# A change to a kernel

A Trainium2 kernel in raw Bass. Each change is traced through the code before it is run; then its result is given, and at the end why.

## The inputs

From the reference program:

~~~python
kernel_name = 'mk_adaln_ffn_d2_seqx_r4_59dd1c'
~~~

The reference program's inputs, by name, type and shape:

~~~text
x: float32 [8, 256, 512]
itok_Bx257_0_4111: int32 [8, 257]
itok_B_37_3939: int32 [8]
itok_B_0_6: int32 [8]
L0_cond_Wq: float32 [512, 512]
L0_cond_Wk: float32 [256, 512]
L0_cond_Wv: float32 [256, 512]
L0_cond_Wo: float32 [512, 512]
L0_cond_q_norm_scale: float32 [64]
L0_cond_k_norm_scale: float32 [64]
L0_cond_k_blocks: float32 [4112, 4, 16, 64]
L0_cond_v_blocks: float32 [4112, 4, 16, 64]
L0_ffn_gate_w: float32 [8, 512]
L0_ffn_W: float32 [512, 512]
L0_ffn_atoms: float32 [64, 4096]
L0_ffn_expert_atom_weights: float32 [8, 64]
L0_ffn_importance: float32 [8, 4096]
L0_ffn_mask_idx: int32 [4096]
L1_cond_W: float32 [512, 512]
L1_cond_A: float32 [8, 16, 512]
L1_cond_Bm: float32 [8, 512, 16]
L1_cond_scalings: float32 [8]
L1_ffn_gate_w: float32 [512, 8]
L1_ffn_fc1_w: float32 [8, 512, 512]
L1_ffn_fc1_b: float32 [8, 512]
L1_ffn_fc2_w: float32 [8, 512, 512]
L1_ffn_fc2_b: float32 [8, 512]
L1_ffn_alpha: float32 [8]
~~~

## The kernel

This version passes the check below. Parts that the changes do not touch are left out, as marked.

~~~python
import numpy as np
import concourse.bass as bass
from concourse import mybir
from contextlib import ExitStack
F32 = mybir.dt.float32
BF16 = mybir.dt.bfloat16
I32 = mybir.dt.int32
ALU = mybir.AluOpType
ACT = mybir.ActivationFunctionType
AX = mybir.AxisListType.X
P = 128
NB, T, D = 8, 256, 512
N = NB * T
NT = N // P
KC = D // P
NH, NG, HD = 8, 4, 64
BLK, NBLK = 16, 257
NPHYS = 16 * NBLK
SEQ = BLK * NBLK
WIN = 256
NJ = 2 * WIN
NC = NJ // P
KW = WIN + P
# ... lines 24 to 28 left out
NE = 8
# ... lines 30 to 34 left out
MW = 3
RANK = 16
BIG = 1e30
NQK = NH + NG
QK = NQK * HD
HEADS = (0, 2, 1, 3, 4, 6, 5, 7)
def words(region, off, dims, dt=F32, parts=P):
# ... lines 42 to 46 left out
        return a
# ... lines 48 to 54 stand in the diff
            return ctx.enter_context(nc.sbuf_tensor(name, shape, dt))
# ... lines 56 to 100 left out
        mask = words(R2, 8960, [2, KW])
        key_bias = words(R2, 9728, [2, KW])
# ... lines 103 to 109 left out
        a_rows = words(R3, 0, [NT, D])
# ... lines 111 to 116 left out
        fc1 = words(R2, 0, [KC, NE, D])
        fc2 = words(R1, 0, [KC, NE, D])
        b1_bc = words(R4, 0, [NE, D])
# ... lines 120 to 125 left out
        w1_t = words(R3, 5376, [KC, D])
        lora_a = words(R3, 7424, [KC, P])
        lora_b = sb("lora_b", [P, D])
        x2_rows = words(R4, 0, [NT, D])
# ... lines 130 to 133 left out
        band = sb("band", [P, KW], BF16)
        jrow = sb("jrow", [P, NJ], BF16)
        gate0 = sb("gate0", [P, KC, NE])
        gate1 = sb("gate1", [P, KC, NE])
        wo_g = sb("wo_g", [P, KC, NE])
        w1_g = sb("w1_g", [P, KC, NE])
        b_g = sb("b_g", [P, NE])
        lens_i = sb("lens_i", [P, NB], I32)
# ... lines 142 to 147 stand in the diff
        alpha_bc = sb("alpha_bc", [P, NE])
# ... lines 149 to 194 left out
        meta = sb("meta", [P, 2, NT, MW])
# ... lines 196 to 206 left out
        slot_i = sb("slot_i", [P, 2, NT], I32)
# ... lines 208 to 213 left out
        ps = ctx.enter_context(nc.psum_tensor("ps", [P, 8, 512], F32))
# ... lines 215 to 223 left out
        S = {}
# ... lines 225 to 231 stand in the diff
                     "l_in l_tx l_xt l_mm l_ye l_st k_in k_tx k_xt k_m1 k_hb k_hg k_th k_ht k_m2 k_ye k_yb k_st "
                     "c_in c_x1 c_tx c_xt c_xa c_xe c_h c_x2 c_g c_lg c_st").split():
            S2[name] = sem2(name)
        S4 = {name: [sem(f"{name}_{i}") for i in range(4)] for name in ("x_in", "qkv", "a1", "p1p")}
# ... lines 236 to 250 stand in the diff
                    out[x] = (bk, base[bk] + n[bk])
                    n[bk] += 1
            return out
        def periods(eng, period):
            period(0, "first", 0, 0)
            with eng.Fori(0, NB // 2 - 1) as i:
                period(2 * i + 1, "mid", 1, i)
# ... lines 258 to 261 left out
        def _(sp):
            for dst, src in (
# ... lines 264 to 267 left out
                sp.dma_start(dst, src).then_inc(S["rope_d"], 16)
            for dst, src in (
# ... lines 270 to 275 left out
                sp.dma_start(dst, src).then_inc(S["p0_dma"], 16)
            sp.wait_ge(S["w_qkv"], 16)
            for dst, src in (
# ... lines 279 to 281 left out
                sp.dma_start(dst, src).then_inc(S["sparse_d"], 16)
            chunked = "(k p) n -> p k n"
# ... lines 284 to 300 left out
            def zero_rows(b):
                sp.dma_start(xz[:, b], zero[:, 0:2 * D].unsqueeze(1).broadcast_to([P, NE, 2 * D])).then_inc(S["zrows"], 16)
# ... lines 303 to 313 left out
            sp.dma_start(w_o, d["wo_t"].rearrange(chunked, p=P)).then_inc(S["att_w"], 16)
# ... lines 315 to 320 stand in the diff
            sp.dma_start(q_in, qb_v[:, 1, :, :]).then_inc(S["q_ld"], 16)
            zero_rows(1)
            whole = "(p a) n -> p (a n)"
            sp.dma_start(d["acc0"].rearrange(whole, p=P), d["x"].rearrange(whole, p=P)).then_inc(S["acc_z"], 16)
# ... lines 325 to 337 stand in the diff
                    sp.dma_start(meta_in[:, s, :], meta_d[bass.ds(row, P), :]).then_inc(meta_load, 16)
                def rows_of(t):
                    return [sp.value_load(row_i[0:1, bass.ds(t + s, 1)], min_val=0, max_val=ROWS - P) for s in range(2)]
# ... lines 341 to 346 stand in the diff
                with sp.Fori(0, NTILE // 2 - 1) as i:
                    rows = rows_of(2 * i + 2)
                    for s in range(2):
                        sp.wait_ge(read[s], i + 1)
                        fetch(rows[s], s)
                    sp.wait_ge(meta_read, i + 1)
# ... lines 353 to 369 stand in the diff
            out_v = d["out"].rearrange("(t p) n -> p t n", p=P)
# ... lines 371 to 373 left out
            for s in range(2):
# ... lines 375 to 401 stand in the diff
                pass
        @block.gpsimd
        def _(po):
            po.iota(iot[:, 0:32], [[1, 32]], base=0, channel_multiplier=0)
            po.iota(iot[:, 32:33], [[0, 1]], base=0, channel_multiplier=1)
            po.iota(tile_ii[:], [[1, NTILE]], base=0, channel_multiplier=0)
# ... lines 408 to 420 left out
            po.memset(band[:], 0.0)
            po.drain()
            po.affine_select(out=tri[:], in_=tri[:], compare_op=ALU.is_gt, fill=0.0, base=0,
# ... lines 424 to 433 stand in the diff
            po.tensor_tensor(eq_low, eq_all, low[:].unsqueeze(1).broadcast_to([P, ST, P]), ALU.mult).then_inc(S["eql"], 1)
            def old_rows(b):
                for c in range(2):
                    col = c * NB + b
                    po.indirect_dma_start(out=kv[b % 2][:, c, :], out_offset=None, in_=d["kv_pool"],
                                          in_offset=bass.IndirectOffsetOnAxis(ap=old_idx[:, col:col + 1], axis=0)
                                          ).then_inc(S2["kvc"][b % 2], 16)
            def new_rows(b):
                for c in (2, 3):
                    col = c * NB + b
                    po.indirect_dma_start(out=kv[b % 2][:, c, :], out_offset=None, in_=d["new_kv"],
                                          in_offset=bass.IndirectOffsetOnAxis(ap=new_idx[:, col:col + 1], axis=0)
                                          ).then_inc(S2["kvd"][b % 2], 16)
                po.wait_ge(S2["kvc"][b % 2], 32 * (b // 2 + 1))
                for c in range(2):
                    col = c * NB + b
# ... lines 450 to 467 stand in the diff
                po.wait_ge(S2["p1w"][s], 32 * (NT // 2))
            for b in range(2):
                new_rows(b)
            po.wait_ge(S["cell_ok"], 1)
            po.wait_ge(S["zdone"], 16 * 11)
            mst = d["m_buf"][0:CELLS, :].rearrange("(k p r) e -> p k (r e)", k=KC, p=P)
            for b in range(NB):
# ... lines 475 to 478 left out
                if b < NB // 2:
                    for t in range(b * ST // 4, (b + 1) * ST // 4):
                        if t:
                            po.wait_ge(S["mscat"], 16 * t)
                        po.indirect_dma_start(out=d["m_buf"],
                                              out_offset=bass.IndirectOffsetOnAxis(ap=cell_i[:, t:t + 1], axis=0),
                                              in_=tot[:, t, :], in_offset=None, compute_op=ALU.add
                                              ).then_inc(S["mscat"], 16)
                if b == NB // 2 - 1:
                    po.wait_ge(S["mscat"], 16 * ST)
                    po.wait_ge(S["att_w"], 32)
                    po.wait_ge(S["tot_p"], 1)
# ... lines 491 to 497 stand in the diff
                        if m == 2 * KC - 2:
                            po.wait_ge(S["zrows"], 16 * (NB + 1))
                        po.wait_ge(S["mstage"], 16 * (m + 1))
                        po.tensor_tensor(m_w[:, k, :, r:r + 256], stage.rearrange("p (r e) -> p e r", e=NE),
                                         w0_t[:, k, r:r + 256].unsqueeze(1).broadcast_to([P, NE, 256]), ALU.add
                                         ).then_inc(S["m_done"], 1)
                        if m + 1 < 2 * KC:
                            m += 1
                            po.wait_ge(S["m_done"], m)
# ... lines 507 to 513 stand in the diff
                    if t and sums[0] is sums[1]:
# ... lines 515 to 518 left out
                    po.indirect_dma_start(out=sums[s],
                                          out_offset=bass.IndirectOffsetOnAxis(ap=tok_i[:, s:s + 1], axis=0),
                                          in_=y_sb[s], in_offset=None, bounds_check=N - 1, oob_is_err=False,
                                          compute_op=ALU.add).then_inc(stored[s], 16)
# ... lines 523 to 529 stand in the diff
            for s in range(2):
                po.wait_ge(S2["k_st"][s], 16 * (NTILE // 2))
        @block.tensor
        def _(pe):
            def chunks(out, lhs, rhs, first=True, last=True):
                for k in range(KC):
# ... lines 536 to 567 left out
            pe.wait_ge(S["wgt_ok"], 1)
# ... lines 569 to 574 stand in the diff
                    b, n = banks[qt]
                    wait(pe, bc[b], n)
                    turn4(ps[:, b, :], q_in[:, qt, :]).then_inc(bk[b], 1)
            def turn_k(s, banks):
                for p in range(2):
                    b, n = banks[p]
                    wait(pe, bc[b], n)
                    for c in range(NC):
                        m = pe.transpose(ps[:, b, c * P:(c + 1) * P], kv[s][:, c, p * P:(p + 1) * P], ident[:])
                    m.then_inc(bk[b], 1)
            def dots(B, u, s):
                qt, h = u // NH, HEADS[u % NH]
                g = h // 2
                base, p, jj = 64 * (g % 2), g // 2, (g // 2) * 2 + h % 2
                wait(pe, S["s_mx"], 16 * B + u - 1)
                pe.matmul(ps[:, 2 + u % 2, 0:KW], q_t[s][base:base + 64, jj, qt * P:(qt + 1) * P],
                          k_t[s][base:base + 64, p, qt * P:qt * P + KW], start=True, stop=True).then_inc(S["s_dot"], 1)
# ... lines 592 to 597 left out
            def mix(B, u, s):
                qt, h = u // NH, HEADS[u % NH]
                wait(pe, S["s_pe"], 16 * B + u + 1)
                if u % NH == 0:
                    wait(pe, S["s_norm"], 2 * B + qt - 1)
# ... lines 603 to 606 left out
            def tail(at, x, norms):
                b, n = at["o" + x]
                wait(pe, S["s_norm"], norms)
                wait(pe, bc[b], n)
                turn4(ps[:, b, :], o_sb).then_inc(bk[b], 1)
            def project(at, x):
                b, n = at["a" + x]
                wait(pe, bc[0], at["o" + x][1] + 1)
                wait(pe, bc[b], n)
                chunks(ps[:, b, :], lambda k: o_t[:, k, :], lambda k: w_o[:, k, :]).then_inc(bk[b], 1)
                b, n = at["g" + x]
                chunks(ps[:, b, 0:NE], lambda k: o_t[:, k, :], lambda k: wo_g[:, k, :]).then_inc(bk[b], 1)
            def count(at, n):
                b, m = at["rt"]
                wait(pe, S["r_sel"], n)
                wait(pe, bc[b], m)
                sel = selb16[:].rearrange("p t e -> p (t e)")
                pe.matmul(ps[:, b, 0:2 * NE], tri[:], sel, start=True, stop=True)
                pe.matmul(ps[:, b, 2 * NE:4 * NE], ones[:], sel, start=True, stop=True).then_inc(bk[b], 1)
            def period(B, kind, s, i):
# ... lines 627 to 634 stand in the diff
                    if u >= 3 or kind != "first":
                        mix(B if u >= 3 else B - 1, (u - 3) % 16, s if u >= 3 else 1 - s)
                    if u == 4 and "o1" in at:
                        tail(at, "1", 2 * B)
                    if u == 5 and "a1" in at:
                        project(at, "1")
# ... lines 641 to 647 stand in the diff
                        turn_k(1 - s, (at["k0"], at["k1"]))
# ... lines 649 to 656 left out
            pe.wait_ge(S["att_w"], 32)
            pe.wait_ge(S["cell_ok"], 1)
# ... lines 659 to 664 left out
            at = uses(NB, "after")
# ... lines 666 to 671 stand in the diff
                pe.wait_ge(load[s], 16 * i + 16)
                wait(pe, done[s], i)
                turn4(ps[:, s, :], xs_in[s]).then_inc(turned[s], 1)
            def layer0(i, more):
                es = [pe.value_load(ex_i[0:1, bass.ds(2 * i + s, 1)], min_val=0, max_val=NE - 1) for s in range(2)]
# ... lines 677 to 688 left out
            pe.wait_ge(S["w5"], 48)
# ... lines 690 to 693 left out
            def count1(n):
                wait(pe, S["r_sel"], NB + n)
# ... lines 696 to 698 left out
                pe.matmul(ps[:, 7, 64 + 2 * NE:64 + 4 * NE], ones[:], sel, start=True, stop=True).then_inc(S["c_rt"], 1)
            def linear(i, first, more):
                for s in range(2):
                    pe.wait_ge(S2["c_xt"][s], i + 1)
                    wait(pe, S2["c_xe"][s], i)
                    chunks(ps[:, 2 + s, 0:P], lambda k: lora_a[:, k, :], lambda k: x1_t[s][:, k, :]).then_inc(S2["c_xa"][s], 1)
                for s in range(2):
# ... lines 706 to 710 left out
                    pe.matmul(ps[:, 4 + s, :], xa_t[s], lora_b[:], start=False, stop=True).then_inc(S2["c_h"][s], 1)
                    if s == 1 and not first:
                        wait(pe, S["c_rtc"], i)
# ... lines 714 to 721 left out
            with pe.Fori(1, NT // 2 - 1) as i:
# ... lines 723 to 728 stand in the diff
            def layer1(i, more):
                es = [pe.value_load(ex_i[0:1, bass.ds(2 * i + s, 1)], min_val=0, max_val=NE - 1) for s in range(2)]
                for s in range(2):
                    pe.wait_ge(S2["k_xt"][s], i + 1)
                    wait(pe, S2["k_hb"][s], i)
                    chunks(ps[:, 2 + s, :], lambda k: xs_t[s][:, k, :], lambda k: fc1[:, k, es[s], :]
# ... lines 735 to 752 left out
        def _(ac):
            chunked = "(k p) n -> p k n"
            ac.dma_start(gate0[:], d["gate0_t"].rearrange(chunked, p=P)).then_inc(S["raw_dma"], 16)
            ac.dma_start(gate1[:], d["gate1"].rearrange(chunked, p=P)).then_inc(S["raw_dma"], 16)
            ac.dma_start(raw_wo, d["wo"].rearrange(chunked, p=P)).then_inc(S["raw_dma"], 16)
            ac.dma_start(raw_w1, d["w1"].rearrange(chunked, p=P)).then_inc(S["raw_dma"], 16)
            ac.dma_start(raw_b, d["b_o"].rearrange(chunked, p=P)).then_inc(S["raw_dma"], 16)
            ac.dma_start(wqkv, d["wqkv_t"].rearrange(chunked, p=P)).then_inc(S["w_qkv"], 16)
# ... lines 761 to 774 left out
            with ac.Fori(0, NT // 4) as i:
                for pair in range(2):
                    for x in range(2):
# ... lines 778 to 781 left out
                        ac.wait_ge(S2["p1w"][x], 64 * i + 32 * pair)
# ... lines 783 to 788 stand in the diff
            def out_of(use, dst):
                b, n = use
                wait(ac, bk[b], n + 1)
                ac.activation(dst, ps[:, b, :] if len(dst.shape) == 2 else ps[:, b, :].rearrange("p (a b) -> p a b", b=P),
                              ACT.Copy).then_inc(bc[b], 1)
# ... lines 794 to 820 left out
            for qt in range(2):
                out_of((qt, 0), q_t[0][:, :, qt * P:(qt + 1) * P])
            for p in range(2):
                out_of((p, 1), k_t[0][:, p, :])
            periods(ac, period)
# ... lines 826 to 832 stand in the diff
                    wait(ac, S2["l_mm"][s], i)
                    ac.activation(xs_t[s].rearrange(flat), ps[:, s, :], ACT.Copy).then_inc(S2["l_xt"][s], 1)
                ac.wait_ge(S["l_mi"], 32 * i + 32)
                wait(ac, S["l_mt"], i)
                ac.activation(ew[:], meta_in[:, :, 1:3], ACT.Exp).then_inc(S["l_ex"], 1)
            layer0(0)
            with ac.Fori(1, NTILE // 2) as i:
# ... lines 840 to 845 stand in the diff
                    wait(ac, S2["c_h"][s], i)
                    ac.activation(x1_t[s].rearrange(flat), ps[:, s, :], ACT.Copy).then_inc(S2["c_xt"][s], 1)
            def soft(i):
                ac.wait_ge(S["r_l"], i + 1)
                ac.activation(lg[:].rearrange(flat), lg[:].rearrange(flat), ACT.Exp).then_inc(S["r_lexp"], 1)
            turned(0)
            with ac.Fori(0, NT // 2 - 1) as i:
# ... lines 853 to 858 stand in the diff
                for s in range(2):
# ... lines 860 to 862 left out
        def _(ve):
# ... lines 864 to 895 left out
            TS(ang2, ang2, float(np.float32(np.pi / 2)), None, ALU.add).then_inc(S["rope_in"], 1)
# ... lines 897 to 904 left out
            TS(cell_i[:], ms_i[:], D - 1, 9, ALU.bitwise_and, ALU.logical_shift_left)
# ... lines 906 to 911 stand in the diff
# ... lines 912 to 915 left out
            for b in range(NB):
                s0 = ve.value_load(ints[0:1, b:b + 1], min_val=0, max_val=(SEQ - WIN + P) // BLK + 8)
# ... lines 918 to 985 left out
            ve.drain().then_inc(S["idx_ok"], 1)
# ... lines 987 to 1009 left out
            with ve.Fori(0, NT // 4) as i:
                for pair in range(2):
                    for x in range(2):
                        ve.wait_ge(S4["a1"][2 * pair + x], i + 1)
# ... lines 1014 to 1060 left out
            CP(cell_i[:], cell_f[:])
# ... lines 1062 to 1079 stand in the diff
                ve.memset(junk[:, 0:1], 0.0)
# ... lines 1081 to 1083 left out
                ve.tensor_tensor_reduce(out=msk_s[u % 2], in0=ps[:, 2 + u % 2, 0:KW], in1=mask[:, u // NH, :], scale=1.0,
# ... lines 1085 to 1087 left out
            def norm(B, qt):
                wait(ve, S["s_pv"], 16 * B + 8 * qt + 8)
# ... lines 1090 to 1097 left out
            def row(at, x, t):
                b, n = at["a" + x]
                wait(ve, bk[b], n + 1)
                ve.memset(junk[:, 2:3], 0.0)
                CP(a_rows[:, t, :], ps[:, b, :]).then_inc(bc[b], 1)
                b, n = at["g" + x]
                wait(ve, bk[b], n + 1)
                TS(lg[:, int(x), :], ps[:, b, 0:NE], 50.0, -50.0, ALU.min, ALU.max).then_inc(bc[b], 1)
# ... lines 1106 to 1109 left out
            def choose(layer):
                ve.drain()
                src = lg
                for c, oh in ((0, oh1), (1, oh2)):
                    red(rr[:], src[:])
                    ve.drain()
                    CP(best2[:, c, :], rr[:])
                    TT(t1[:], src[:], b3(rr[:]), ALU.is_equal)
                    ve.drain()
                    TT(t1[:], t1[:], rb(rev[:]), ALU.mult)
                    ve.drain()
                    red(rr[:], t1[:])
                    ve.drain()
# ... lines 1123 to 1133 stand in the diff
                        TT(t1[:], oh[:], rb(alpha_bc[:]), ALU.mult)
                        ve.drain()
                        red(rr[:], t1[:], ALU.add)
                        ve.drain()
                        CP(al[:, c, :], rr[:])
            def place(t, layer, pre, tot_b, done):
                ve.drain()
                if layer == 0:
                    TT(diff[:], best2[:, 1, :], best2[:, 0, :], ALU.subtract)
                else:
                    TT(diff[:], best2[:, 0, :], best2[:, 1, :], ALU.add)
                    ve.drain()
                    ve.reciprocal(rs2[:], diff[:])
                    ve.drain()
                    TT(best2[:], best2[:], rs2[:].unsqueeze(1).broadcast_to([P, 2, 2]), ALU.mult)
                TT(t1[:], pre.rearrange("p (t e) -> p t e", e=NE), rb(run[:]), ALU.add)
                CP(t2[:], tot_b.rearrange("p (t e) -> p t e", e=NE)).then_inc(*done)
                ve.drain()
                TT(t1[:, 1, :], t1[:, 1, :], t2[:, 0, :], ALU.add)
# ... lines 1153 to 1158 stand in the diff
                    ve.drain()
                    red(slot_f[:, c, :], t2[:], ALU.add)
                ve.drain()
                CP(slot_i[:, :, bass.ds(t, 2)], slot_f[:])
                if layer == 0:
                    CP(meta[:, :, bass.ds(t, 2), 1], diff[:].unsqueeze(1).broadcast_to([P, 2, 2]))
                    CP(meta[:, 1, bass.ds(t, 2), 2], diff[:])
# ... lines 1166 to 1176 stand in the diff
                    return ins
                ve.drain()
                step(TT(ntf[0][:], run[:], region0[:], ALU.subtract))
                step(TS(ntf[0][:], ntf[0][:], float(P - 1), None, ALU.add))
# ... lines 1181 to 1199 left out
                ve.drain().then_inc(S["r_ok"], 1)
                CP(run[:], region0[:])
            def period(B, kind, s, i):
                at = uses(B, kind)
                for u in range(2 * NH):
# ... lines 1205 to 1207 left out
                    if u == 3 and "o1" in at:
                        norm(B - 1, 1)
# ... lines 1210 to 1220 stand in the diff
                        row(at, "0", 2 * B)
            ve.memset(meta[:], 0.0)
            ve.drain()
            TS(meta[:, :, :, 0], iof[:, 0:NT].unsqueeze(1).broadcast_to([P, 2, NT]), float(P), 1.0, ALU.mult, ALU.add)
            ve.drain()
            TS(meta[:, :, :, 0], meta[:, :, :, 0], part[:, 0:1], None, ALU.add)
# ... lines 1227 to 1232 left out
            periods(ve, period)
# ... lines 1234 to 1243 stand in the diff
                ve.drain()
                ve.scalar_tensor_tensor(tok_f[:], tok_f[:], -1.0, meta_in[:, :, 0], ALU.add, ALU.add)
                ve.drain()
            with ve.Fori(0, NTILE // 2) as i:
                tokens(i, S["l_mi"])
                ve.wait_ge(S["l_ex"], i + 1)
# ... lines 1250 to 1253 left out
                TT(w_row[:], w_row[:], ew[:, :, 1], ALU.mult).then_inc(S["l_mt"], 1)
# ... lines 1255 to 1263 left out
            def make_x1(i, s):
                ve.wait_ge(S2["c_in"][s], 32 * i + 32)
                ve.memset(junk[:, 8 + s:9 + s], 0.0)
                if not isinstance(i, int) or i > 0:
                    ve.wait_ge(S2["c_st"][s], 16 * i)
# ... lines 1269 to 1271 left out
                TT(x1[s], x_row[s], y1[s], ALU.add).then_inc(S2["c_x1"][s], 1)
# ... lines 1273 to 1279 stand in the diff
                    TS(xa_t[s], ps[:, 2 + s, 0:P], sel_b[:, bass.ds(i, 1)], None, ALU.mult).then_inc(S2["c_xe"][s], 1)
                if more:
                    make_x1(i + 1, 0)
# ... lines 1283 to 1289 stand in the diff
                    ve.wait_ge(S2["c_g"][s], i + 1)
# ... lines 1291 to 1294 left out
                TT(lg[:], lg[:], b3(rr[:]), ALU.subtract).then_inc(S["r_l"], 1)
                ve.wait_ge(S["r_lexp"], i + 1)
                red(rr[:], lg[:], ALU.add)
                ve.drain()
# ... lines 1299 to 1313 stand in the diff
            def turned1(i):
                for s in range(2):
                    ve.wait_ge(S2["k_tx"][s], i + 1)
                    wait(ve, S2["k_m1"][s], i)
                    CP(xs_t[s].rearrange(flat), ps[:, s, :]).then_inc(S2["k_xt"][s], 1)
            def layer1(i, more):
                es = [ve.value_load(ex_i[0:1, bass.ds(2 * i + s, 1)], min_val=0, max_val=NE - 1) for s in range(2)]
                tokens(i, S["k_mi"])
                CP(w_row[:], meta_in[:, :, 1]).then_inc(S["k_mt"], 1)
                ve.drain()
                for s in range(2):
                    ve.wait_ge(S2["k_m1"][s], i + 1)
                    TT(h_sb[s], ps[:, 2 + s, :], b1_bc[:, es[s], :], ALU.add).then_inc(S2["k_hb"][s], 1)
                if isinstance(i, int):
                    ve.wait_ge(S["b2_d"], 16)
# ... lines 1329 to 1347 left out
def kernel(**inputs):
# ... lines 1349 to 1390 left out
    for name, v in ins.items():
        v = t(v)
        arrays["in_" + name] = v
        d[name] = nc.dram_tensor("in_" + name, v.shape, mybir.dt.from_np(v.dtype), kind="ExternalInput").ap()
    for name, shape in (("new_kv", [N, D]), ("qn", [N, D]), ("m_buf", [CELLS + P, NE]), ("xs", [ROWS, D]),
                        ("meta0", [ROWS, MW]), ("meta1", [ROWS, MW]),
# ... lines 1397 to 1402 stand in the diff
~~~

## The check

Each version is built for the chip and then run in the instruction-level simulator with its race detector on. The run must end, and the outputs must be finite and agree with the reference within bounds. A version can fail by a data race, a semaphore race, a deadlock, NaN or inf, wrong values, a read of memory that it has not written, or a refusal by the build. The simulator fills memory that was never written with NaN and refuses most reads of bytes that still belong to an earlier tile. The race detector takes semaphore waits and drains, with what follows from them, as order. Queue order serves between TensorE's matmuls and transposes, except in the row-tile case below; on another engine it does not order a compute instruction's write after an earlier compute instruction's read, whatever the distance. It also counts as data races, when nothing orders them, two engines on one PSUM bank and 32-partition quadrant, reads included; two matmuls from different row tiles of one tiling mode into one bank and quadrant; and two Pool instructions in which different Q7 cores both read or both write the same 16 partitions, the cores being counted from each operand's start partition. A wait on an engine's compute instruction covers its earlier compute instructions. Most reads of SBUF or PSUM bytes last written under another tensor's name are refused, padding included.

## Change 1, to the kernel above

~~~diff
--- before.py
+++ after.py
@@ -48,7 +48,7 @@
     names = "abcd"[:len(dims)]
     return a.rearrange(f"p ({' '.join(names)}) -> p {' '.join(names)}",
                        **{c: int(d) for c, d in zip(names[1:], dims[1:])})
-def program(nc, d):
+def program(nc, d, STOP=99):
     ctx = ExitStack()
     with ctx:
         def sb(name, shape, dt=F32):
@@ -142,6 +142,8 @@
         ints = sb("ints", [P, 64], I32)
         lens = sb("lens", [P, NB])
         lo = sb("lo", [P, NB])
+        neg_len = sb("neg_len", [P, NB])
+        room = sb("room", [P, NB])
         first = sb("first", [P, NB])
         adapt_i = sb("adapt_i", [P, NB], I32)
         scal_bc = sb("scal_bc", [P, NE])
@@ -225,7 +227,7 @@
         for name in ("rope_d p0_dma sparse_d w_qkv raw_dma consts zero_ok eqa eql rope_in rope_r rope_ok idx_ok eaw_in imp_s eaw_ok eaw_p eaw_c "
                      "delta wgt_ok tot_p cell_ok pre_w pre_c zdone zrows mscat "
                      "s_dot s_mx s_exp s_pt s_pe s_pv s_norm mstage m_done att_w q_ld "
-                     "r_sel r_slot r_ok l_ex l_mi k_mi l_mt k_mt r_l r_lexp acc_z xs_sc x2_sc x2_sc2 w5 b1_d b2_d fc1_d fc2_d c_rt c_rtc outs").split():
+                     "r_sel r_slot r_ok l_ex l_mi k_mi l_mt k_mt r_l r_lexp acc_z xs_sc x2_sc x2_sc2 mt_sc mt2_sc w5 b1_d b2_d fc1_d fc2_d c_rt c_rtc outs").split():
             S[name] = sem(name)
         S2 = {}
         for name in ("bk bc ssd rec root p1o p1w kvd kvc "
@@ -236,15 +238,14 @@
         def wait(eng, semaphore, value):
             if not isinstance(value, int) or value > 0:
                 eng.wait_ge(semaphore, value)
-        ORDER = (("o1", 0), ("a1", 1), ("g1", 0), ("q0", 0), ("q1", 1), ("rt", 0), ("k0", 0), ("k1", 1),
+        ORDER = (("o1", 0), ("a1", 1), ("g1", 0), ("q0", 0), ("q1", 1), ("k0", 0), ("k1", 1), ("rt", 1),
                  ("o0", 0), ("a0", 1), ("g0", 0))
         KINDS = {"first": ("q0", "q1", "k0", "k1", "o0", "a0", "g0"),
                  "mid": tuple(x for x, _ in ORDER),
                  "last": ("o1", "a1", "g1", "rt", "o0", "a0", "g0"),
                  "after": ("o1", "a1", "g1", "rt")}
         def uses(B, kind):
-            base = {"first": (2, 2), "mid": (7 * B - 1, 4 * B + 1), "last": (7 * B - 1, 4 * B + 1),
-                    "after": (7 * NB - 3, 4 * NB - 1)}[kind]
+            base = {"first": (2, 2), "mid": (6 * B, 5 * B), "last": (6 * B, 5 * B), "after": (6 * NB - 2, 5 * NB - 2)}[kind]
             n, out = [0, 0], {}
             for x, bk in ORDER:
                 if x in KINDS[kind]:
@@ -315,6 +316,13 @@
             sp.dma_start(w0_t, d["w0_t"].rearrange(chunked, p=P)).then_inc(S["att_w"], 16)
             for s in range(2):
                 sp.wait_ge(S2["p1w"][s], 32 * (NT // 2))
+            if STOP in (1, 11):
+                sp.wait_ge(S["idx_ok"], 1)
+                sp.wait_ge(S["cell_ok"], 1)
+                sp.wait_ge(S["att_w"], 32)
+                sp.dma_start(d["out"], d["qn" if STOP == 1 else "new_kv"]).then_inc(S["outs"], 16)
+                sp.wait_ge(S["outs"], 16)
+                return
             qb_v = d["qn"].rearrange("(b t p) n -> p b t n", t=2, p=P)
             sp.dma_start(q_in, qb_v[:, 0, :, :]).then_inc(S["q_ld"], 16)
             sp.wait_ge(S2["bk"][1], 1)
@@ -325,13 +333,19 @@
             sp.dma_start(d["acc1"].rearrange("(p a) n -> p a n", p=P).rearrange("p (c e) n -> p c (e n)", e=4),
                          zero.unsqueeze(1).broadcast_to([P, NT // 4, 2048])).then_inc(S["acc_z"], 16)
             with sp.Fori(0, NB - 2) as b:
-                sp.wait_ge(S2["bk"][1], 4 * b + 3)
+                sp.wait_ge(S2["bk"][1], 5 * b + 3)
                 sp.dma_start(q_in, qb_v[:, b + 2, :, :]).then_inc(S["q_ld"], 16)
                 zero_rows(b + 2)
             sp.dma_start(d["xs"][NE * N:ROWS, :].rearrange("(p a) n -> p (a n)", p=P),
                          zero[:, 0:D].unsqueeze(1).broadcast_to([P, (ROWS - NE * N) // P, D])
                          ).then_inc(S["zrows"], 16)
-            def expert_io(meta_d, load, read, meta_load, meta_read):
+            if STOP == 2:
+                sp.wait_ge(S["r_ok"], 1)
+                sp.wait_ge(S["zrows"], 16 * (NB + 1))
+                sp.dma_start(d["out"].rearrange("(t p) n -> p t n", p=P), a_rows).then_inc(S["outs"], 16)
+                sp.wait_ge(S["outs"], 16)
+                return
+            def expert_io(meta_d, load, read, meta_sent, meta_load, meta_read):
                 def fetch(row, s):
                     sp.dma_start(xs_in[s], d["xs"][bass.ds(row, P), :]).then_inc(load[s], 16)
                 def fetch_meta(row, s):
@@ -341,6 +355,7 @@
                 rows = rows_of(0)
                 for s in range(2):
                     fetch(rows[s], s)
+                sp.wait_ge(meta_sent, 32 * NT)
                 for s in range(2):
                     fetch_meta(rows[s], s)
                 yield
@@ -353,17 +368,10 @@
                     for s in range(2):
                         fetch_meta(rows[s], s)
             sp.wait_ge(S["r_ok"], 1)
-            sp.wait_ge(S["xs_sc"], 64 * NT)
+            sp.wait_ge(S["xs_sc"], 32 * NT)
             sp.wait_ge(S["zrows"], 16 * (NB + 1))
-            io = expert_io(d["meta0"], S2["l_in"], S2["l_tx"], S["l_mi"], S["l_mt"])
+            io = expert_io(d["meta0"], S2["l_in"], S2["l_tx"], S["mt_sc"], S["l_mi"], S["l_mt"])
             next(io)
-            sp.wait_ge(S["m_done"], 2 * KC)
-            fc1_v = d["fc1"].rearrange("e (k p) n -> p k e n", p=P)
-            for k in range(KC):
-                sp.dma_start(fc1[:, k], fc1_v[:, k]).then_inc(S["fc1_d"], 16)
-            sp.dma_start(w1_t, d["w1_t"].rearrange(chunked, p=P)).then_inc(S["w5"], 16)
-            sp.dma_start(lora_a, d["a_t"].rearrange(chunked, p=P)).then_inc(S["w5"], 16)
-            sp.dma_start(lora_b[:], d["b_t"]).then_inc(S["w5"], 16)
             for _ in io:
                 pass
             acc_v = [d[f"acc{x}"].rearrange("(t p) n -> p t n", p=P) for x in range(2)]
@@ -375,27 +383,31 @@
                 sp.wait_ge(S2["l_st"][s], 16 * (NTILE // 2))
             for s in range(2):
                 load_sums(s, s)
-            fc2_v = d["fc2"].rearrange("e (k p) n -> p k e n", p=P)
             def x_io(c0, c1):
                 with sp.Fori(c0, c1) as i:
                     for s in range(2):
                         sp.wait_ge(S2["c_x1"][s], i + 1)
                         load_sums(2 * i + 2 + s, s)
                         sp.dma_start(out_v[:, 2 * i + s, :], x1[s]).then_inc(S2["c_st"][s], 16)
-            for k in range(KC):
-                sp.dma_start(fc2[:, k], fc2_v[:, k]).then_inc(S["fc2_d"], 16)
-            x_io(0, 6)
-            sp.wait_ge(S["x2_sc"], 32 * NT)
-            sp.dma_start(b1_bc, d["b1"].partition_broadcast(P)).then_inc(S["b1_d"], 16)
-            x_io(6, NT // 2 - 1)
+            x_io(0, NT // 2 - 1)
             for s in range(2):
                 sp.wait_ge(S2["c_x1"][s], NT // 2)
                 sp.dma_start(out_v[:, NT - 2 + s, :], x1[s]).then_inc(S2["c_st"][s], 16)
+            if STOP == 5:
+                sp.wait_ge(S["r_ok"], 2)
+                sp.wait_ge(S["x2_sc2"], 16 * NT)
+                sp.wait_ge(S["mt2_sc"], 32 * NT)
+                sp.wait_ge(S["fc1_d"], 64)
+                sp.wait_ge(S["fc2_d"], 64)
+                sp.wait_ge(S["b1_d"], 16)
+                sp.wait_ge(S2["c_st"][0], 16 * (NT // 2))
+                sp.wait_ge(S2["c_st"][1], 16 * (NT // 2))
+                return
             sp.wait_ge(S["r_ok"], 2)
-            sp.wait_ge(S["x2_sc2"], 32 * NT)
+            sp.wait_ge(S["x2_sc2"], 16 * NT)
             for s in range(2):
                 sp.wait_ge(S2["c_tx"][s], NT // 2)
-            io = expert_io(d["meta1"], S2["k_in"], S2["k_tx"], S["k_mi"], S["k_mt"])
+            io = expert_io(d["meta1"], S2["k_in"], S2["k_tx"], S["mt2_sc"], S["k_mi"], S["k_mt"])
             next(io)
             sp.dma_start(b2_bc, d["b2"].partition_broadcast(P)).then_inc(S["b2_d"], 16)
             for _ in io:
@@ -424,10 +436,10 @@
                              pattern=[[1, P]], channel_multiplier=-1)
             po.affine_select(out=low[:], in_=low[:], compare_op=ALU.is_gt, fill=0.0, base=0,
                              pattern=[[-1, P]], channel_multiplier=1)
-            po.affine_select(out=band[:], in_=band[:], compare_op=ALU.is_gt, fill=-BIG, base=0,
+            po.affine_select(out=band[:], in_=band[:], compare_op=ALU.is_gt, fill=1.0, base=0,
                              pattern=[[1, KW]], channel_multiplier=-1)
             po.drain()
-            po.affine_select(out=band[:], in_=band[:], compare_op=ALU.is_ge, fill=-BIG, base=WIN,
+            po.affine_select(out=band[:], in_=band[:], compare_op=ALU.is_ge, fill=1.0, base=WIN,
                              pattern=[[-1, KW]], channel_multiplier=1)
             po.drain().then_inc(S["consts"], 1)
             po.wait_ge(S["eqa"], 1)
@@ -450,18 +462,18 @@
                     po.indirect_dma_start(out=kv[b % 2][:, c, :], out_offset=None, in_=d["new_kv"],
                                           in_offset=bass.IndirectOffsetOnAxis(ap=new_idx[:, col:col + 1], axis=0),
                                           bounds_check=N - 1, oob_is_err=False).then_inc(S2["kvd"][b % 2], 16)
-            def scatter(rows, meta_d, b, n, done):
+            def scatter(rows, meta_d, b, n, done, meta_done):
                 po.wait_ge(S["r_slot"], n)
-                for t in (2 * b, 2 * b + 1):
-                    for c in range(2):
-                        po.indirect_dma_start(out=d["xs"],
-                                              out_offset=bass.IndirectOffsetOnAxis(ap=slot_i[:, c, t:t + 1], axis=0),
-                                              in_=rows[:, t, :], in_offset=None).then_inc(done, 16)
-                        po.indirect_dma_start(out=meta_d,
-                                              out_offset=bass.IndirectOffsetOnAxis(ap=slot_i[:, c, t:t + 1], axis=0),
-                                              in_=meta[:, c, t, :], in_offset=None).then_inc(done, 16)
+                for dst, src, signal in ((d["xs"], lambda t, c: rows[:, t, :], done), (meta_d, lambda t, c: meta[:, c, t, :], meta_done)):
+                    for t in (2 * b, 2 * b + 1):
+                        for c in range(2):
+                            po.indirect_dma_start(out=dst,
+                                                  out_offset=bass.IndirectOffsetOnAxis(ap=slot_i[:, c, t:t + 1], axis=0),
+                                                  in_=src(t, c), in_offset=None).then_inc(signal, 16)
             po.wait_ge(S["idx_ok"], 1)
             po.wait_ge(S["pre_w"], 1)
+            if STOP in (1, 11):
+                return
             for b in range(2):
                 old_rows(b)
             for s in range(2):
@@ -491,7 +503,7 @@
                     po.dma_start(stage, mst[:, KC - 1, 0:2048]).then_inc(S["mstage"], 16)
                 if b >= 1:
                     po.wait_ge(S["zrows"], 16 * b)
-                    scatter(a_rows, d["meta0"], b - 1, b, S["xs_sc"])
+                    scatter(a_rows, d["meta0"], b - 1, b, S["xs_sc"], S["mt_sc"])
                 if b >= NB // 2:
                     for m in range(2 * (b - NB // 2), 2 * (b - NB // 2) + 2):
                         k, r = KC - 1 - m // 2, 256 * (m % 2)
@@ -507,7 +519,9 @@
                             po.dma_start(stage, mst[:, KC - 1 - m // 2, 2048 * (m % 2):2048 * (m % 2 + 1)]
                                          ).then_inc(S["mstage"], 16)
             po.wait_ge(S["zrows"], 16 * NB)
-            scatter(a_rows, d["meta0"], NB - 1, NB, S["xs_sc"])
+            scatter(a_rows, d["meta0"], NB - 1, NB, S["xs_sc"], S["mt_sc"])
+            if STOP <= 2:
+                return
             def accumulate(sums, made, stored):
                 for t in range(NTILE):
                     s = t % 2
@@ -523,7 +537,12 @@
             po.wait_ge(S["acc_z"], 32)
             accumulate((d["acc0"], d["acc1"]), S2["l_ye"], S2["l_st"])
             for b in range(NB):
-                scatter(x2_rows, d["meta1"], b, NB + b + 1, S["x2_sc"] if b < NB // 2 else S["x2_sc2"])
+                if b == NB - 2:
+                    po.wait_ge(S["x2_sc"], 16 * NT)
+                    po.dma_start(b1_bc, d["b1"].partition_broadcast(P)).then_inc(S["b1_d"], 16)
+                scatter(x2_rows, d["meta1"], b, NB + b + 1, S["x2_sc" if b < NB // 2 else "x2_sc2"], S["mt2_sc"])
+            if STOP <= 5:
+                return
             for s in range(2):
                 po.wait_ge(S2["c_st"][s], 16 * (NT // 2))
             accumulate((d["out"], d["out"]), S2["k_ye"], S2["k_st"])
@@ -569,6 +588,8 @@
             for t in range(ST):
                 m = pe.matmul(ps[:, 3, t * NE:(t + 1) * NE], eq_all[:, t, :], wgt[:, t, :], start=True, stop=True)
             m.then_inc(S["tot_p"], 1)
+            if STOP in (1, 11):
+                return
             bk, bc = S2["bk"], S2["bc"]
             def turn_q(s, banks):
                 for qt in range(2):
@@ -627,8 +648,8 @@
                 at = uses(B, kind)
                 for u in range(2 * NH):
                     if u == 0:
-                        wait(pe, bc[0], 7 * B - 3 if kind != "first" else 2)
-                        wait(pe, bc[1], 4 * B if kind != "first" else 2)
+                        wait(pe, bc[0], 6 * B - 2 if kind != "first" else 2)
+                        wait(pe, bc[1], 5 * B - 1 if kind != "first" else 2)
                     dots(B, u, s)
                     if u >= 2 or kind != "first":
                         turn_p(B if u >= 2 else B - 1, (u - 2) % 16)
@@ -641,7 +662,7 @@
                     if u == 7 and "q0" in at:
                         wait(pe, S["q_ld"], 16 * (B + 2))
                         turn_q(1 - s, (at["q0"], at["q1"]))
-                    if u == 9 and "rt" in at:
+                    if u == 11 and "rt" in at:
                         count(at, B)
                     if u == 10 and "k0" in at:
                         wait(pe, S2["kvd"][1 - s], 64 * (i + 2) if kind != "first" else 64)
@@ -666,6 +687,8 @@
             tail(at, "1", 2 * NB)
             project(at, "1")
             count(at, NB)
+            if STOP == 2:
+                return
             pe.wait_ge(S["r_ok"], 1)
             pe.wait_ge(S["m_done"], NB)
             def turn_x(load, done, turned, i, s):
@@ -723,6 +746,8 @@
                 linear(i, False, True)
             linear(NT // 2 - 1, False, False)
             count1(NT // 2)
+            if STOP == 5:
+                return
             pe.wait_ge(S["r_ok"], 2)
             pe.wait_ge(S["fc1_d"], 16 * KC)
             pe.wait_ge(S["fc2_d"], 16 * KC)
@@ -783,6 +808,8 @@
                         ac.activation(qkv_out[x][:, QK:2 * D], ps[:, 2 * s + 1, QK - D:D], ACT.Copy).then_inc(S4["a1"][s], 1)
                     ac.wait_ge(S2["rec"][0], 2 * i + pair + 1)
                     ac.activation(root[:].rearrange(flat), rstd[:].rearrange(flat), ACT.Sqrt).then_inc(S2["root"][0], 1)
+            if STOP in (1, 11):
+                return
             ac.wait_ge(S["eaw_p"], 1)
             ac.activation(eaw_t[:], ps[0:64, 2, 0:NE], ACT.Copy).then_inc(S["eaw_c"], 1)
             bk, bc = S2["bk"], S2["bc"]
@@ -826,7 +853,17 @@
             evac(NB - 1, 14)
             evac(NB - 1, 15)
             out_of(uses(NB, "after")["o1"], o_t.rearrange(flat))
-            ac.wait_ge(S["xs_sc"], 64 * NT)
+            if STOP == 2:
+                return
+            ac.wait_ge(S["xs_sc"], 32 * NT)
+            ac.wait_ge(S["m_done"], 2 * KC)
+            ac.wait_ge(S["r_ok"], 1)
+            ac.dma_start(w1_t, d["w1_t"].rearrange(chunked, p=P)).then_inc(S["w5"], 16)
+            ac.dma_start(lora_a, d["a_t"].rearrange(chunked, p=P)).then_inc(S["w5"], 16)
+            ac.dma_start(lora_b[:], d["b_t"]).then_inc(S["w5"], 16)
+            fc1_v = d["fc1"].rearrange("e (k p) n -> p k e n", p=P)
+            for k in range(KC):
+                ac.dma_start(fc1[:, k], fc1_v[:, k]).then_inc(S["fc1_d"], 16)
             def layer0(i):
                 for s in range(2):
                     ac.wait_ge(S2["l_tx"][s], i + 1)
@@ -840,6 +877,9 @@
                 layer0(i)
             for s in range(2):
                 ac.wait_ge(S2["l_st"][s], 16 * (NTILE // 2))
+            fc2_v = d["fc2"].rearrange("e (k p) n -> p k e n", p=P)
+            for k in range(KC):
+                ac.dma_start(fc2[:, k], fc2_v[:, k]).then_inc(S["fc2_d"], 16)
             def turned(i):
                 for s in range(2):
                     ac.wait_ge(S2["c_tx"][s], i + 1)
@@ -853,6 +893,8 @@
                 turned(i + 1)
                 soft(i)
             soft(NT // 2 - 1)
+            if STOP == 5:
+                return
             for s in range(2):
                 ac.wait_ge(S2["c_st"][s], 16 * (NT // 2))
             with ac.Fori(0, NTILE // 2) as i:
@@ -906,6 +948,8 @@
             TS(cell_j[:], ms_i[:], 9, None, ALU.arith_shift_right)
             ve.drain()
             CP(first[:], ints[:, 0:8])
+            TS(neg_len[:], lens[:], -1.0, None, ALU.mult)
+            TS(room[:], lens[:], -1.0, float(SEQ), ALU.mult, ALU.add)
             CP(lo[:], ints[:, 8:16])
             CP(part[:, 1:3], ints[:, 16:18])
             TS(rev[:], iof[:, 0:NE], -1.0, float(NE), ALU.mult, ALU.add)
@@ -1062,18 +1106,17 @@
             ve.wait_ge(S["tot_p"], 1)
             CP(tot[:].rearrange(flat), ps[:, 3, 0:ST * NE])
             ve.drain().then_inc(S["cell_ok"], 1)
+            if STOP in (1, 11):
+                return
             bk, bc = S2["bk"], S2["bc"]
             def build_mask(B, qt):
-                kb, tmp = key_bias[:, 0, :], key_bias[:, 1, :]
+                out1, out2 = key_bias[:, 0, :], key_bias[:, 1, :]
                 jr = jrow[:, qt * P:qt * P + KW]
-                TS(kb, jr, lens[:, bass.ds(B, 1)], 0.0, ALU.add, ALU.is_ge)
-                TS(tmp, jr, lens[:, bass.ds(B, 1)], float(SEQ), ALU.add, ALU.is_lt)
-                ve.drain()
-                TT(kb, kb, tmp, ALU.mult)
-                ve.drain()
-                TS(kb, kb, -1.0, BIG, ALU.add, ALU.mult)
-                ve.drain()
-                TT(mask[:, qt, :], band[:], kb, ALU.add)
+                ve.scalar_tensor_tensor(out1, jr, neg_len[:, bass.ds(B, 1)], band[:], ALU.is_lt, ALU.max)
+                ve.drain()
+                ve.scalar_tensor_tensor(out2, jr, room[:, bass.ds(B, 1)], out1, ALU.is_ge, ALU.max)
+                ve.drain()
+                TS(mask[:, qt, :], out2, -BIG, None, ALU.mult)
                 ve.drain()
             def top(B, u):
                 wait(ve, S["s_dot"], 16 * B + u + 1)
@@ -1123,11 +1166,13 @@
                     TT(oh[:], rb(rev[:]), b3(rr[:]), ALU.is_equal)
                     ve.drain()
                     if oh is oh1:
+                        yield
                         ve.scalar_tensor_tensor(t2[:].rearrange(flat), oh[:].rearrange(flat), -BIG, lg[:].rearrange(flat),
                                                 ALU.mult, ALU.add)
                         ve.drain()
                         src = t2
                 TT(selb16[:], oh1[:], oh2[:], ALU.add).then_inc(S["r_sel"], 1)
+                yield
                 if layer == 1:
                     for c, oh in ((0, oh1), (1, oh2)):
                         ve.drain()
@@ -1153,6 +1198,7 @@
                 TT(run[:], run[:], t2[:, 0, :], ALU.add)
                 ve.drain()
                 TT(run[:], run[:], t2[:, 1, :], ALU.add)
+                yield
                 for c, oh in ((0, oh1), (1, oh2)):
                     ve.drain()
                     TT(t2[:], t1[:], oh[:], ALU.mult)
@@ -1166,11 +1212,12 @@
                 else:
                     TT(meta[:, :, bass.ds(t, 2), 1], best2[:], al[:], ALU.mult)
                 ve.drain().then_inc(S["r_slot"], 1)
+                yield
             def place0(at, t):
                 b, n = at["rt"]
                 wait(ve, bk[b], n + 1)
                 ve.memset(junk[:, 3:4], 0.0)
-                place(t, 0, ps[:, b, 0:2 * NE], ps[:, b, 2 * NE:4 * NE], (bc[b], 1))
+                return place(t, 0, ps[:, b, 0:2 * NE], ps[:, b, 2 * NE:4 * NE], (bc[b], 1))
             def tiles():
                 def step(ins):
                     ve.drain()
@@ -1210,11 +1257,17 @@
                     if u == 6 and "a1" in at:
                         row(at, "1", 2 * B - 1)
                     if u == 7 and "rt" in at:
-                        choose(0)
-                    if u == 8 and kind != "last":
+                        chosen = choose(0)
+                        next(chosen)
+                    if u == 8 and "rt" in at:
+                        next(chosen)
+                    if u == 9 and kind != "last":
                         build_mask(B + 1, 0)
-                    if u == 10 and "rt" in at:
-                        place0(at, 2 * B - 2)
+                    if u == 12 and "rt" in at:
+                        placed = place0(at, 2 * B - 2)
+                        next(placed)
+                    if u == 13 and "rt" in at:
+                        next(placed)
                     if u == 11:
                         norm(B, 0)
                     if u == 14:
@@ -1234,10 +1287,14 @@
             norm(NB - 1, 1)
             at = uses(NB, "after")
             row(at, "1", NT - 1)
-            choose(0)
-            place0(at, NT - 2)
+            for _ in choose(0):
+                pass
+            for _ in place0(at, NT - 2):
+                pass
             tiles()
-            ve.wait_ge(S["xs_sc"], 64 * NT)
+            if STOP == 2:
+                return
+            ve.wait_ge(S["xs_sc"], 32 * NT)
             def tokens(i, load):
                 ve.wait_ge(load, 32 * i + 32)
                 TS(tok_f[:], meta_in[:, :, 0], 0.0, float(4 * N), ALU.is_equal, ALU.mult)
@@ -1273,7 +1330,7 @@
             def place1(i):
                 ve.wait_ge(S["c_rt"], i + 1)
                 ve.memset(junk[:, 3:4], 0.0)
-                place(2 * i, 1, ps[:, 7, 64:64 + 2 * NE], ps[:, 7, 64 + 2 * NE:64 + 4 * NE], (S["c_rtc"], 1))
+                return place(2 * i, 1, ps[:, 7, 64:64 + 2 * NE], ps[:, 7, 64 + 2 * NE:64 + 4 * NE], (S["c_rtc"], 1))
             def linear(i, first, more):
                 for s in range(2):
                     ve.wait_ge(S2["c_xa"][s], i + 1)
@@ -1283,7 +1340,8 @@
                     make_x1(i + 1, 1)
                 for s in range(2):
                     if s == 1 and not first:
-                        place1(i - 1)
+                        for _ in place1(i - 1):
+                            pass
                     ve.wait_ge(S2["c_h"][s], i + 1)
                     ve.memset(junk[:, 5 + s:6 + s], 0.0)
                     CP(x2_rows[:, 2 * i + s, :], ps[:, 4 + s, :]).then_inc(S2["c_x2"][s], 1)
@@ -1299,15 +1357,19 @@
                 ve.reciprocal(rs2[:], rr[:])
                 ve.drain()
                 TT(lg[:], lg[:], b3(rs2[:]), ALU.mult)
-                choose(1)
+                for _ in choose(1):
+                    pass
             make_x1(0, 0)
             make_x1(0, 1)
             linear(0, True, True)
             with ve.Fori(1, NT // 2 - 1) as i:
                 linear(i, False, True)
             linear(NT // 2 - 1, False, False)
-            place1(NT // 2 - 1)
+            for _ in place1(NT // 2 - 1):
+                pass
             tiles()
+            if STOP == 5:
+                return
             ve.wait_ge(S["b1_d"], 16)
             for s in range(2):
                 ve.wait_ge(S2["c_st"][s], 16 * (NT // 2))
@@ -1397,6 +1459,6 @@
                         ("acc0", [N, D]), ("acc1", [N, D])):
         d[name] = nc.dram_tensor(name, shape, F32, kind="Internal").ap()
     d["out"] = nc.dram_tensor("out_x", [N, D], F32, kind="ExternalOutput").ap()
-    program(nc, d)
+    program(nc, d, 99)
     r = run_bass_kernel_spmd(nc, [arrays], core_ids=[0])
     return r.results[0]["out_x"].reshape(NB, T, D)
~~~

### Trace

1. The hunks in order.
- `STOP=99`: early returns under `STOP`.
- New tiles `neg_len`, `room`; new semaphores `mt_sc`, `mt2_sc`.
- `ORDER`: `rt` goes from bank 0 to bank 1, after `k1`; new `base` and period-start counts.
- SP: q reload wait `5*b+3`; `meta_sent` before the meta fetch; fc1, w1, lora and fc2 loads go to ACT, the `b1_bc` load to Pool.
- Pool: `band` becomes 0/1; `scatter` sends rows, then meta, on two semaphores.
- PE: `count` from u=9 to u=11.
- VE: `build_mask` rewritten; `choose` and `place` become generators spread over u=7, 8, 12, 13; the mask build goes to u=9.

2. `STOP`. The call is `program(nc, d, 99)`. No test of 1, 11, 2, 5, `<= 2` or `<= 5` holds, so no early return is taken. The two tiles add 64 bytes a partition before padding. The printed name lists give about 62 + 2·38 + 16 = 154 semaphores, under the 256 on the core, of which some are reserved.

3. Bank counts. Prologue (2,2). "first" adds q0,k0,o0,g0 on bank 0 → 6 and q1,k1,a0 on bank 1 → 5; B=1 base is (6,5). A mid period adds six (o1,g1,q0,k0,o0,g0) and five (a1,q1,k1,rt,a0), so B=7 base is (42,35). "last" adds 4 and 3 → (46,38), equal to `6 * NB - 2`, `5 * NB - 2`. Counts agree.

4. Period-start waits. B=1: bc[0] ≥ 4 = 2+q0+k0; bc[1] ≥ 4 = 2+q1+k1. B=2: 10 and 9, everything of period 1 but o0,g0 and a0. B=7: 40 and 34, likewise. These require q and k copied out, and from B=2 on rt as well, which VE releases at its u=12.

5. Does `sp.wait_ge(S2["bk"][1], 5 * b + 3)` protect `q_in`? b=0: 3, q1 of period 0. b=1: period 1 has a1→6, q1→7, k1→8; the wait is 8, one use later than needed. b=5: base 25, k1→28, wait 28. It is never early. The next consumer is PE's `S["q_ld"], 16 * (B + 2)` at u=7 of the following period, while k1 comes at u=10 of this one, so no cycle.

6. Can `bc[1]`, incremented by both ACT and VE, be met by the wrong increment? Each PE use waits `bc[b]` ≥ n before it raises `bk[b]`, and each reader waits `bk[b]` ≥ n+1. Release n+1 therefore cannot precede release n. `project` skips a wait for g, but waits `bc[0]` ≥ o+1, and g directly follows o. Bank 1's rt is read by the TT and then the CP carrying `then_inc(*done)`; a0's matmul waits for that, so no bank conflict.

7. Deadlock around rt? At u=11 PE issues `dots` for 11, then `count` waits r_sel (VE u=8) and bc[1] past k1. k1 was transposed at u=10 and ACT must release it. VE's rt read is at u=12, after its top(12), which needs PE's dots(12), after count: that direction closes. ACT's place for k1's `out_of` lies in lines 794 to 820, left out. If it stood behind an exponential needing dots(12), PE and ACT would block. The printed lines do not show that. In "after", tail, project and count face VE's row, choose, place in the same sequence; r_sel reaches 8.

8. Generators. u=7 runs to the first `yield` after oh1 and a drain; u=8 resumes at the `t2` line and ends after `selb16`. Only `if layer == 1` work follows, so abandoning it loses nothing for layer 0. top(8) between them has printed operands `msk_s`, `mask`, `junk`, none of them choose's. `place0` returns the generator after its bank wait; u=12 runs through `run`, u=13 runs slots and meta and raises `r_slot`. `row(at, "0", ...)` rewrites `lg` only at u=14. Layer 1 callers exhaust both generators, and so do the final ones.

9. Mask values. `band` is 1 where j ≤ p or j > p+256. out1 = max(jr < −len, band); out2 = max(jr ≥ SEQ−len, out1); mask = −1e30·out2. The old validity was jr+len ≥ 0 and < SEQ: the same set. The masked value differs (−1e30 instead of up to −2e30), with the same zero exponential. Both tensor inputs are SBUF and drains separate dependent steps. At u=9 mask slot 0 is free, as tops 0 to 7 used it and drains intervene.

10. Is `lens` written before `neg_len`? A drain precedes the new lines; the write of `lens` is in left-out lines. It cannot be settled here. `neg_len` itself is drained long before the attention phase.

11. Scatter counts. 16 tiles × 2 × 16 = 512 = `32 * NT` for xs_sc, mt_sc and mt2_sc. Halves: 8×2×16 = 256 = `16 * NT` for x2_sc and x2_sc2. All are full totals. Layer 1 rewrites `meta` and `slot_i`; could an old meta scatter still be reading them? VE's `tokens` waited `l_mi`, whose DMA SP issued after `sp.wait_ge(meta_sent, 32 * NT)`, so every meta0 scatter has ended.

12. Moved loads. SP's old waits before fc1 were r_ok, xs_sc, zrows 16·(NB+1), m_done. ACT keeps xs_sc, m_done, r_ok. The zrows one appears lost, but Pool at `m == 2 * KC - 2` waits `16 * (NB + 1)` before its m_done, and ACT waits m_done 8. w1_t and lora_a (R3 words 5376 to 7936) overlay a_rows, whose readers are the xs scatters counted by xs_sc. fc2 in R1 keeps both `l_st` waits on ACT. Pool's m_done needs nothing from ACT's later work.

13. `b1_bc` covers R4 words 0 to 4095, x2_rows tiles 0 to 7. Pool waits x2_sc 256, exactly the readers of those tiles, all issued by then (b<4). VE waits b1_d only after `tiles()`, and the load at b=6 waits on nothing later. x_io now runs straight from 0 to 7 with the same c_x1 waits; second-half rows are still guarded by x2_sc2 on SP.

14. Weighing: every count and moved wait that can be worked closes. The riskiest new access is rt on bank 1, closed by `wait(pe, bc[b], m)` and the `bk`/`bc` chain; the residual doubts are ACT's unseen k1 release and the unseen write of `lens`. The forecast is that the version passes.

Verdict before the run: it passes the check (chance of passing: 80 in 100).

### Result

The version passed the check.

## Why change 1 passed

A near version deadlocked:

~~~text
DeadlockException: Deadlock detected!
simulate(): machine quiescent with 6 timeline(s) still parked — deadlock:
  Core 0: DVE waits for PE, PE waits for DVE.
  The program has branches, so an instruction said to be still to come may never run.
  Core 0: DVE is stuck at I-5794 (Memset, kernel.py:1219): bk_1 (Sem163) is 39 and must be >= 40. PE I-2917 (Matmult, kernel.py:646) would add 1, but comes 2 instructions after I-2915, where PE is stuck.
[cut]
~~~

From that version to this one:

~~~diff
--- before.py
+++ after.py
@@ -1288,7 +1288,8 @@
             at = uses(NB, "after")
             row(at, "1", NT - 1)
-            for part_of in (choose(0), place0(at, NT - 2)):
-                for _ in part_of:
-                    pass
+            for _ in choose(0):
+                pass
+            for _ in place0(at, NT - 2):
+                pass
             tiles()
             if STOP == 2:
~~~

The easiest place to break is the end of attention, where generators replaced plain calls. `choose` is itself a generator: calling it issues nothing until it is iterated. `place0` is a plain function: calling it at once issues `wait(ve, bk[b], n + 1)` and the `junk` memset, then does `return place(...)`.

The passing lines `for _ in choose(0):` and then `for _ in place0(at, NT - 2):` drain `choose` before `place0` is called. Its `selb16` write therefore raises `r_sel` ahead of the bank wait.

The near version's `for part_of in (choose(0), place0(at, NT - 2)):` builds the tuple first, so the wait and memset precede every instruction of `choose`. In "after", bank 1 starts at 38; `a1` makes `bk_1` 39, and `rt` must make it 40. The message has DVE stuck at a Memset with `bk_1` 39, needing 40. PE's `count(at, NB)` waits `r_sel` 8, but only the seven mid and last periods had raised it. I-2915 is likely that wait, and I-2917 the `ones` matmul that would add the 1. The cycle follows from the code and the message: DVE's `r_sel` increment stands behind its bank wait, and PE's `bk_1` increment stands behind its `r_sel` wait.

On a chip. No chip run of this version is shown, and a pass in the simulator leaves that open.

The trace in hindsight. The forecast was right. Steps 3, 7 and 8 carry it: step 3's bank 1 base of 38 gives the 40 of the message, and step 7 has VE's "row, choose, place in the same sequence" with `r_sel` reaching 8. Step 8 saw that "`place0` returns the generator after its bank wait", yet did not ask when that wait is issued relative to `choose`; step 14 named rt on bank 1 as the riskiest access, took the `bk`/`bc` chain to close it, and did not weigh this order. Steps 7 and 10 left doubts on unprinted lines, ACT's release of `k1` and the write of `lens`; the pass settles both for the simulator.

To carry over. When straight calls become generators, check which waits a wrapper issues at the call and which only on iteration, and that no such early wait precedes the increment its partner engine needs.
